# A change to a kernel

A Trainium2 kernel in raw Bass. Each change is traced through the code before it is run; then its result is given, and at the end why.

## The inputs

The reference program's inputs, by name, type and shape:

~~~text
L0_attn_x: float32 [2, 1024, 512]
L0_attn_log_decay: float32 [16]
L0_attn_Wq: float32 [512, 512]
L0_attn_Wk: float32 [512, 512]
L0_attn_Wv: float32 [512, 512]
L0_attn_Wo: float32 [512, 512]
L0_attn_Wg1: float32 [512, 32]
L0_attn_Wg2: float32 [32, 512]
L0_attn_norm_w: float32 [512]
L0_ffn_W1: float32 [2048, 512]
L0_ffn_W2: float32 [512, 2048]
L0_ffn_W3: float32 [2048, 512]
L1_attn_z: float32 [4, 512, 512]
L1_attn_W_bc: float32 [128, 512]
L1_attn_W_dt: float32 [512, 64]
L1_attn_b_dt: float32 [512]
L1_attn_A_log: float32 [512, 32]
L1_attn_D_param: float32 [512]
L1_ffn_w_gate_up: float32 [4096, 512]
L1_ffn_w_down: float32 [512, 2048]
~~~

## The kernel

This version passes the check below. Parts that the changes do not touch are left out, as marked.

~~~python
from contextlib import ExitStack
import concourse.bass as bass
from concourse import mybir
F32 = mybir.dt.float32
F32R = mybir.dt.float32r
BF16 = mybir.dt.bfloat16
ALU = mybir.AluOpType
ACT = mybir.ActivationFunctionType
P = 128
D = 512
KD = D // P
BATCH, SEQ = 2, 1024
TOK = BATCH * SEQ
TT = 512
NT = TOK // TT
TILES_PER_SEQ = SEQ // TT
HID = 2048
NH, HD = 16, 32
HPT = P // HD
CH = 128
CPT = TT // CH
NS = 32
RK = 64
# ... lines 24 to 27 left out
C_ID, C_MEAN, C_HEAD, C_HAD, C_DIFF, C_MASK, C_POS, C_BD = (i * P for i in range(8))
C_REV = 8 * P
C_M1, C_M2, C_EPS = C_REV + 1, C_REV + 2, C_REV + 3
# ... lines 31 to 33 left out
class Prog:
    def __init__(self, nc, ctx):
        self.nc, self.ctx = nc, ctx
    def sb(self, name, shape, dt=F32):
        return self.ctx.enter_context(self.nc.sbuf_tensor(name, shape, dt))
    def ps(self, name, shape, dt=F32):
        return self.ctx.enter_context(self.nc.psum_tensor(name, shape, dt))
    def sem(self, name):
        return self.nc.alloc_semaphore(name)
# ... lines 43 to 46 left out
def hadamard_phase(nc, const, w2n, aw_hi, aw_lo, w2h, cn, aw, x_dram, x, s_x):
    NC = HID // P
    STAGES = NC.bit_length() - 1
# ... lines 50 to 62 left out
        last = bufs[STAGES % 2]
# ... lines 64 to 66 left out
            def _(sp):
                sp.dma_start(a[:, :, :], w2n).then_inc(s_w2, 16)
                sp.dma_start(const[:, :], cn).then_inc(s_const, 16)
                for t in range(NT):
                    sp.dma_start(x[:, :, t * TT:(t + 1) * TT], x_dram[:, :, t * TT:(t + 1) * TT]).then_inc(s_x[t], 16)
                for i in range(4):
                    sp.wait_ge(s_lo, i)
                    sp.dma_start(aw_raw[:, 0], aw[i]).then_inc(s_aw, 16)
                for c in range(0, NC, 4):
                    sp.wait_ge(s_ev, c + 4)
                    sp.dma_start(w2h[:, c:c + 4, :], other[:, c:c + 4, :]).then_inc(s_out, 16)
                sp.wait_ge(s_out, 16 * (NC // 4))
            @block.vector
            def _(dve):
                dve.wait_ge(s_w2, 16)
                for s in range(STAGES):
                    h = 1 << s
                    src = bufs[s % 2][:, :, :].rearrange("p (g two h) d -> p g two (h d)", two=2, h=h)
                    dst = bufs[(s + 1) % 2][:, :, :].rearrange("p (g two h) d -> p g two (h d)", two=2, h=h)
                    if s:
                        dve.wait_ge(s_stage, 2 * s)
                    dve.tensor_tensor(dst[:, :, 0], src[:, :, 0], src[:, :, 1], ALU.add).then_inc(s_stage, 1)
                    dve.tensor_tensor(dst[:, :, 1], src[:, :, 0], src[:, :, 1], ALU.subtract).then_inc(s_stage, 1)
            @block.tensor
            def _(pe):
                pe.wait_ge(s_stage, 2 * STAGES)
                pe.wait_ge(s_const, 16)
                for c in range(NC):
                    if c >= 4:
                        pe.wait_ge(s_ev, c - 3)
                    pe.matmul(acc[:, c % 4], const[:, C_HAD:C_HAD + P], last[:, c, :]).then_inc(s_mm, 1)
            @block.scalar
            def _(act):
                for i in range(4):
                    act.wait_ge(s_aw, 16 * (i + 1))
                    act.copy(aw_hi[:, i], aw_raw[:, 0]).then_inc(s_hi, 1)
                for c in range(NC):
                    act.wait_ge(s_mm, c + 1)
                    act.mul(other[:, c, :], acc[:, c % 4], float(HID) ** -0.5).then_inc(s_ev, 1)
            @block.gpsimd
            def _(pool):
                for i in range(4):
                    pool.wait_ge(s_hi, i + 1)
                    pool.tensor_tensor(aw_lo[:, i], aw_raw[:, 0], aw_hi[:, i].bitcast(F32), ALU.subtract)\
                        .then_inc(s_lo, 1)
def attention_phase(nc, const, x, s_x, aw_hi, aw_lo, ld_tok, ld_feat, ld_cols, wg1_d, wg2_d, nw_d):
    with ExitStack() as ctx:
# ... lines 114 to 133 left out
        st = p.sb("state", [P, KD, CH])
# ... lines 135 to 144 left out
        s_dexp, s_dm = p.sem("decay_exp"), p.sem("decay_masked")
        s_xh, s_xl = p.sem("attn_xh"), p.sem("attn_xl")
        s_pj = p.sem("proj_done")
        s_at, s_dt = p.sem("proj_taken_by_act"), p.sem("proj_taken_by_dve")
# ... lines 149 to 161 left out
        TPS = TILES_PER_SEQ
# ... lines 163 to 166 left out
        with nc.Block() as block:
            @block.sync
            def _(sp):
                sp.dma_start(ldt, ld_tok).then_inc(s_sm, 16)
                sp.dma_start(ldf, ld_feat).then_inc(s_sm, 16)
                sp.dma_start(nw, nw_d).then_inc(s_sm, 16)
                sp.dma_start(kdec[:, :], ld_cols).then_inc(s_sm, 16)
                sp.dma_start(wg1[:, :, :], wg1_d).then_inc(s_sm, 16)
                sp.dma_start(wg2[:, :], wg2_d).then_inc(s_sm, 16)
            @block.tensor
            def _(pe):
                pe.wait_ge(s_sm, 96)
                def tile(b, u):
# ... lines 180 to 186 left out
                    def project(name, w, m):
                        out = bank(at[name] + m)
                        for k in range(KD):
                            mm = three_passes(pe, out, aw_hi[:, w, k, m * P:(m + 1) * P],
                                              aw_lo[:, w, k, m * P:(m + 1) * P],
                                              xh[:, k, :], xl[:, k, :], k == 0, k == KD - 1)
                        mm.then_inc(s_pj, 1)
# ... lines 194 to 198 left out
                    for c in range(CPT):
                        out = bank(at["v"] + c)
                        cs = slice(c * CH, (c + 1) * CH)
                        for k in range(KD):
                            mm = three_passes(pe, out, xh[:, k, cs], xl[:, k, cs],
# ... lines 204 to 206 left out
                    for k in range(KD):
                        mm = pe.matmul(g1_ps, wg1[:, k, :], x[:, k, bass.ts(t, TT)],
# ... lines 209 to 215 left out
                    for c in range(CPT):
                        out = bank(at["kT"] + c)
                        for m in range(KD):
                            mm = pe.transpose(out[:, m * P:(m + 1) * P], kT[:, m, c * CH:(c + 1) * CH],
                                              const[:, C_ID:C_ID + P])
                        mm.then_inc(s_pj, 1)
                    for c in range(CPT):
                        n = CPT * t + c
                        cs = slice(c * CH, (c + 1) * CH)
                        for j in range(HPT):
                            r = slice(j * HD, (j + 1) * HD)
                            pe.wait_ge(s_pr, HPT * n)
                            for m in range(KD):
                                mm = pe.matmul(scores[:, j, m, :], kT[r, m, cs], qT[r, m, cs])
# ... lines 230 to 238 left out
                        for m in range(KD):
                            mm = pe.matmul(u_ps[:, m, :], kd[:, c, m * P:(m + 1) * P], v[:, c, m * P:(m + 1) * P])
                        mm.then_inc(s_u, 1)
                        for j in range(HPT):
                            pe.wait_ge(s_pr, HPT * n + j + 1)
                            for m in range(KD):
                                h = m * HPT + j
                                mm = pe.matmul(o_ps[j * HD:(j + 1) * HD, m, :], v[:, c, h * HD:(h + 1) * HD],
# ... lines 247 to 260 left out
            def _(act):
                act.wait_ge(s_sm, 96)
                for j in range(HPT):
                    for m in range(KD):
                        h = m * HPT + j
                        act.activation(dmask[:, j, m, :], const[:, C_DIFF:C_DIFF + P], ACT.Exp,
                                       scale=ldt[:, h:h + 1]).then_inc(s_dexp, 1)
                for m in range(KD):
                    act.activation(qdec[:, m, :], const[:, C_POS:C_POS + P], ACT.Exp,
                                   scale=ldf[:, m:m + 1]).then_inc(s_dexp, 1)
                act.activation(kdec[:, :], kdec[:, :], ACT.Exp,
                               scale=const[:, C_REV:C_REV + 1]).then_inc(s_dexp, 1)
# ... lines 273 to 275 left out
                with act.Fori(0, NT) as t:
# ... lines 277 to 291 left out
                    for m in range(KD):
# ... lines 293 to 295 left out
                        act.activation(sd[:, m % 2], proj[:, (at["norm"] + m) % 2], ACT.Sqrt,
                                       bias=const[:, C_EPS:C_EPS + 1]).then_inc(s_at, 1)
# ... lines 298 to 300 left out
            def _(dve):
# ... lines 302 to 358 left out
                with dve.Fori(0, BATCH) as b:
                    dve.wait_ge(s_st, (SEQ // CH + 1) * b)
                    dve.memset(st[:, :, :], 0.0).then_inc(s_st, 1)
                    with dve.Fori(0, TPS) as u:
                        tile(b, u)
def layernorm_phase(nc, const, tag, x, xh=None, xl=None, out=None):
    with ExitStack() as ctx:
# ... lines 366 to 371 left out
        s_m, s_c, s_q, s_v, s_s, s_r, s_x, s_h, s_l, s_o = (p.sem(f"{tag}_{n}") for n in (
            "mean", "centred", "squares", "var", "sd", "rstd", "x", "hi", "lo", "stored"))
        with nc.Block() as block:
            def tiles(eng, stages):
                with eng.Fori(0, NT // 2) as i:
                    for stage in stages:
                        for s in range(2):
                            stage(2 * i + s, s, 2 * i)
            @block.tensor
            def _(pe):
                def means(t, s, done):
                    pe.wait_ge(s_c, done)
                    for k in range(KD):
                        mm = pe.matmul(mean[:, s], const[:, C_MEAN:C_MEAN + P], x[:, k, bass.ts(t, TT)],
                                       start=(k == 0), stop=(k == KD - 1))
                    mm.then_inc(s_m, 1)
                def variances(t, s, done):
                    pe.wait_ge(s_q, t + 1)
                    pe.wait_ge(s_s, done)
                    for k in range(KD):
                        mm = pe.matmul(var[:, s], const[:, C_MEAN:C_MEAN + P], sq[:, s, k, :],
                                       start=(k == 0), stop=(k == KD - 1))
                    mm.then_inc(s_v, 1)
                tiles(pe, [means, variances])
            @block.vector
            def _(dve):
                def centre(t, s, done):
                    dve.wait_ge(s_m, t + 1)
                    dve.wait_ge(s_x, done)
                    dve.wait_ge(s_q, done)
                    dve.tensor_tensor(xc[:, s], x[:, :, bass.ts(t, TT)],
                                      mean[:, s].unsqueeze(1).to_broadcast([P, KD, TT]),
                                      ALU.subtract).then_inc(s_c, 1)
                def scale(t, s, done):
                    dve.wait_ge(s_s, t + 1)
                    dve.reciprocal(sd[:, s], sd[:, s]).then_inc(s_r, 1)
                    dve.wait_ge(s_r, t + 1)
                    dve.tensor_tensor(x[:, :, bass.ts(t, TT)], xc[:, s],
                                      sd[:, s].unsqueeze(1).to_broadcast([P, KD, TT]), ALU.mult).then_inc(s_x, 1)
                tiles(dve, [centre, scale])
            @block.scalar
            def _(act):
                def square(t, s, done):
                    act.wait_ge(s_c, t + 1)
                    act.wait_ge(s_v, done)
                    act.activation(sq[:, s], xc[:, s], ACT.Square).then_inc(s_q, 1)
                def root(t, s, done):
                    act.wait_ge(s_v, t + 1)
                    act.wait_ge(s_x, done)
                    act.activation(sd[:, s], var[:, s], ACT.Sqrt, bias=const[:, C_EPS:C_EPS + 1]).then_inc(s_s, 1)
                def high(t, s, done):
                    act.wait_ge(s_x, t + 1)
                    act.copy(xh[:, :, bass.ts(t, TT)], x[:, :, bass.ts(t, TT)]).then_inc(s_h, 1)
                tiles(act, [square, root] + ([high] if xh is not None else []))
            if xh is not None:
                @block.gpsimd
                def _(pool):
                    with pool.Fori(0, NT) as t:
                        pool.wait_ge(s_h, t + 1)
                        pool.tensor_tensor(xl[:, :, bass.ts(t, TT)], x[:, :, bass.ts(t, TT)],
                                           xh[:, :, bass.ts(t, TT)].bitcast(F32), ALU.subtract).then_inc(s_l, 1)
            if out is not None:
                @block.sync
                def _(sp):
                    with sp.Fori(0, NT) as t:
                        sp.wait_ge(s_x, t + 1)
                        sp.dma_start(out[:, :, bass.ts(t, TT)], x[:, :, bass.ts(t, TT)]).then_inc(s_o, 16)
                    sp.wait_ge(s_o, 16 * NT)
def ffn_phase(nc, tag, x, xh, xl, w13_d, w2_d):
    with ExitStack() as ctx:
# ... lines 442 to 455 left out
        s_raw, s_wh, s_wl = (p.sem(f"{tag}_{n}") for n in ("w_in", "w_hi", "w_lo"))
        s_gu, s_s, s_h, s_hh, s_hl, s_y, s_add = (p.sem(f"{tag}_{n}") for n in (
            "gate_up_done", "silu_done", "h_done", "h_hi", "h_lo", "y_done", "y_added"))
        NQ = NT * HC
        with nc.Block() as block:
            @block.sync
            def _(sp):
                with sp.Fori(0, NG) as g:
                    sp.wait_ge(s_wl, 2 * g)
                    sp.dma_start(raw13[:, :, :, :].rearrange("p a k n -> p (a k n)"), w13_d[:, g, :]).then_inc(s_raw, 16)
                    sp.dma_start(raw2[:, :, :].rearrange("p c d -> p (c d)"), w2_d[:, g, :]).then_inc(s_raw, 16)
            @block.gpsimd
            def _(pool):
                with pool.Fori(0, NG // 2) as gp:
                    for slot in range(2):
                        g = gp * 2 + slot
                        pool.wait_ge(s_wh, 2 * g + 2)
                        pool.tensor_tensor(w13l[:, slot], raw13[:, :, :, :], w13h[:, slot].bitcast(F32),
                                           ALU.subtract).then_inc(s_wl, 1)
                        pool.tensor_tensor(w2l[:, slot], raw2[:, :, :], w2h[:, slot].bitcast(F32),
                                           ALU.subtract).then_inc(s_wl, 1)
            @block.tensor
            def _(pe):
                def gate_up(g, t, c, slot):
                    q = (g * NT + t) * HC + c
                    pe.wait_ge(s_h, q + 1)
                    for a, out in ((0, gate), (1, up)):
                        for k in range(KD):
                            cs = slice(c * P, (c + 1) * P)
                            mm = three_passes(pe, out[:, c], w13h[:, slot, a, k, cs], w13l[:, slot, a, k, cs],
                                              xh[:, k, bass.ts(t, TT)], xl[:, k, bass.ts(t, TT)],
                                              k == 0, k == KD - 1)
                    mm.then_inc(s_gu, 1)
                def down(g, t, c, slot):
                    q = (g * NT + t) * HC + c
                    pe.wait_ge(s_hl, q + 1)
                    if c == 0:
                        pe.wait_ge(s_add, g * NT + t)
                    for m in range(KD):
                        ms = slice(m * P, (m + 1) * P)
                        mm = three_passes(pe, y[:, m], w2h[:, slot, c, ms], w2l[:, slot, c, ms],
                                          hh[:, c], hl[:, c], c == 0, c == HC - 1)
                    mm.then_inc(s_y, 1)
                def tile(g, t, slot, before):
                    gate_up(g, t, 0, slot)
                    if before is not None:
                        down(*before)
                    gate_up(g, t, 1, slot)
                    down(g, t, 0, slot)
# ... lines 505 to 517 left out
            def _(act):
                def split(g, slot):
                    act.wait_ge(s_raw, 32 * g + 32)
                    act.wait_ge(s_y, HC + NQ * (g - 1) if not isinstance(g, int) or g else 0)
                    act.copy(w13h[:, slot], raw13[:, :, :, :]).then_inc(s_wh, 1)
                    act.copy(w2h[:, slot], raw2[:, :, :]).then_inc(s_wh, 1)
                def tile(g, t):
                    for c in range(HC):
                        q = (g * NT + t) * HC + c
                        act.wait_ge(s_gu, q + 1)
                        act.wait_ge(s_h, q + 1)
                        act.activation(sg[:, c], gate[:, c], ACT.Silu).then_inc(s_s, 1)
                        act.wait_ge(s_h, q + HC + 1)
                        act.wait_ge(s_y, q + 1)
                        act.copy(hh[:, c], h[:, c]).then_inc(s_hh, 1)
                def groups(gp, last):
                    for slot in range(2):
# ... lines 535 to 538 left out
                        with act.Fori(1, NT) as t:
                            tile(g, t)
                split(0, 0)
                with act.Fori(0, NG // 2 - 1) as gp:
                    groups(gp, False)
                groups(NG // 2 - 1, True)
            @block.vector
            def _(dve):
                dve.sem_inc(s_h, HC)
                dve.sem_inc(s_y, HC)
                def hidden(g, t, c):
                    q = (g * NT + t) * HC + c
                    dve.wait_ge(s_s, q + 1)
                    dve.tensor_tensor(h[:, c], sg[:, c], up[:, c], ALU.mult).then_inc(s_h, 1)
                    dve.wait_ge(s_h, q + HC + 1)
                    dve.wait_ge(s_hh, q + 1)
                    dve.wait_ge(s_y, q + 1)
                    dve.tensor_tensor(hl[:, c], h[:, c], hh[:, c].bitcast(F32), ALU.subtract).then_inc(s_hl, 1)
                def add(g, t):
                    dve.wait_ge(s_y, HC + (g * NT + t + 1) * HC)
                    dve.tensor_tensor(x[:, :, bass.ts(t, TT)], x[:, :, bass.ts(t, TT)], y[:, :, :],
                                      ALU.add).then_inc(s_add, 1)
                def tile(g, t, before):
                    hidden(g, t, 0)
                    if before is not None:
                        dve.wait_ge(s_add, before[0] * NT + before[1])
                        add(*before)
                    hidden(g, t, 1)
                def groups(gp, first):
                    for slot in range(2):
                        g = gp * 2 + slot
                        tile(g, 0, None if first and slot == 0 else (g - 1, NT - 1))
                        with dve.Fori(1, NT) as t:
                            tile(g, t, (g, t - 1))
                groups(0, True)
# ... lines 574 to 790 stand in the diff
    s_x = [nc.alloc_semaphore(f"x_in{t}") for t in range(NT)]
    with ExitStack() as ctx:
        p = Prog(nc, ctx)
        const = p.sb("const", [P, CW])
        x = p.sb("x", [P, KD, TOK])
        with ExitStack() as attn:
            q = Prog(nc, attn)
            aw_hi = q.sb("attn_w_hi_sb", [P, 4, KD, D], F32R)
            aw_lo = q.sb("attn_w_lo_sb", [P, 4, KD, D], F32R)
            hadamard_phase(nc, const, w2n, aw_hi, aw_lo, w2h, cn, aw, x_d, x, s_x)
            attention_phase(nc, const, x, s_x, aw_hi, aw_lo, ld_tok, ld_feat, ld_cols, wg1_d, wg2_d, nw_d)
        with ExitStack() as parts:
            q = Prog(nc, parts)
            xh, xl = q.sb("x_hi0", [P, KD, TOK], F32R), q.sb("x_lo0", [P, KD, TOK], F32R)
# ... lines 805 to 811 stand in the diff
            layernorm_phase(nc, const, "ln2", x, xh, xl)
            ffn_phase(nc, "ffn1", x, xh, xl, w13b, w2b)
        layernorm_phase(nc, const, "ln3", x, out=out)
def kernel(**inputs):
    import ml_dtypes
    import numpy as np
    import concourse.bacc as bacc
    from concourse.bass_utils import run_bass_kernel_spmd
    def rows(w):
        return np.ascontiguousarray(w.reshape(w.shape[0] // P, P, w.shape[1]).transpose(1, 0, 2))
    def grouped(w1t, w3t):
        both = np.stack([rows(w1t), rows(w3t)], axis=1).reshape(P, 2, KD, NG, GW)
        return np.ascontiguousarray(both.transpose(0, 3, 1, 2, 4)).reshape(P, NG, 2 * KD * GW)
    n = {k: np.asarray(v) for k, v in inputs.items()}
    f = np.float32
    i = np.arange(P)
    const = np.zeros((P, CW), f)
    const[:, C_ID:C_ID + P] = np.eye(P)
    const[:, C_MEAN:C_MEAN + P] = 1.0 / D
    const[:, C_HEAD:C_HEAD + P] = (i[:, None] // HD == i[None] // HD) / HD
    had = np.ones((1, 1))
    while len(had) < P:
        had = np.block([[had, had], [had, -had]])
    const[:, C_HAD:C_HAD + P] = had
    const[:, C_DIFF:C_DIFF + P] = np.maximum(i[None] - i[:, None], 0)
# ... lines 837 to 840 left out
    const[:, C_M1] = -(i >= NS).astype(f)
    const[:, C_M2] = -(i >= 2 * NS).astype(f)
    const[:, C_EPS] = EPS
    sel = np.zeros((3 * NS, NS, P), ml_dtypes.bfloat16)
    for s in range(NS):
        sel[s::NS, s] = 1
    ld = n["L0_attn_log_decay"]
    wbc = n["L1_attn_W_bc"].T
    wb, wc = wbc[:, RK:RK + NS], wbc[:, RK + NS:]
    arrays = {
        "x_t": rows(n["L0_attn_x"].reshape(TOK, D).T),
        "const": const,
        "w2a_t": rows(n["L0_ffn_W2"].T),
        "attn_w": np.stack([rows(n[f"L0_attn_{w}"]) for w in ("Wq", "Wk", "Wv", "Wo")]),
        "ld_tok": np.ascontiguousarray(np.broadcast_to(ld, (P, NH))),
        "ld_feat": np.ascontiguousarray(np.repeat(ld, HD).reshape(KD, P).T),
        "ld_cols": np.ascontiguousarray(np.broadcast_to(np.repeat(ld, HD), (P, D))),
        "wg1": rows(n["L0_attn_Wg1"]),
        "wg2": np.ascontiguousarray(n["L0_attn_Wg2"]),
# ... lines 860 to 866 stand in the diff
        "w13b": grouped(n["L1_ffn_w_gate_up"][:HID].T, n["L1_ffn_w_gate_up"][HID:].T),
        "w2b": rows(n["L1_ffn_w_down"].T).reshape(P, NG, HC * D),
    }
    nc = bacc.Bacc("TRN2", target_bir_lowering=False, num_devices=1)
    args = [nc.dram_tensor(f"in_{k}", a.shape, mybir.dt.from_np(a.dtype), kind="ExternalInput").ap()
            for k, a in arrays.items()]
    out = nc.dram_tensor("out_t", (P, KD, TOK), F32, kind="ExternalOutput").ap()
    program(nc, *args, out)
    r = run_bass_kernel_spmd(nc, [{f"in_{k}": a for k, a in arrays.items()}], core_ids=[0])
    got = r.results[0]["out_t"]
    return np.ascontiguousarray(got.transpose(2, 1, 0)).reshape(BATCH, SEQ, D)
~~~

## The check

Each version is built for the chip and then run in the instruction-level simulator with its race detector on. The run must end, and the outputs must be finite and agree with the reference within bounds. A version can fail by a data race, a semaphore race, a deadlock, NaN or inf, wrong values, a read of memory that it has not written, or a refusal by the build. The simulator fills memory that was never written with NaN and refuses most reads of bytes that still belong to an earlier tile. The race detector takes semaphore waits and drains, with what follows from them, as order. Queue order serves between TensorE's matmuls and transposes, except in the row-tile case below; on another engine it does not order a compute instruction's write after an earlier compute instruction's read, whatever the distance. It also counts as data races, when nothing orders them, two engines on one PSUM bank and 32-partition quadrant, reads included; two matmuls from different row tiles of one tiling mode into one bank and quadrant; and two Pool instructions in which different Q7 cores both read or both write the same 16 partitions, the cores being counted from each operand's start partition. A wait on an engine's compute instruction covers its earlier compute instructions. Most reads of SBUF or PSUM bytes last written under another tensor's name are refused, padding included.

## Change 1, to the kernel above

~~~diff
--- before.py
+++ after.py
@@ -574,217 +574,283 @@
                 with dve.Fori(1, NG // 2) as gp:
                     groups(gp, False)
                 add(NG - 1, NT - 1)
-def scan_phase(nc, const, x, sel_d, wbc_d, wdt_d, fp_d):
-    HALVES, HF = 2, KD // 2
+def scan_prepare_phase(nc, const, x, sel, feat, a, delta, du, parts, sel_d, wbc_d, wdt_d, fp_d):
     with ExitStack() as ctx:
         p = Prog(nc, ctx)
-        sel = p.sb("selectors", [3 * NS, NS, P], BF16)
-        wbc = p.sb("w_bc", [P, KD, RK + 6 * NS])
+        bdt = feat[:, 0:KD]
+        wbc = p.sb("w_bc", [P, KD, 2, P])
         wdt = p.sb("w_dt", [RK, D])
-        feat = p.sb("scan_feat", [P, 2 * KD])
-        bdt, dpar = feat[:, 0:KD], feat[:, KD:2 * KD]
-        a = p.sb("a_neg", [P, KD, NS])
-        rank = p.sb("rank", [RK, TT])
-        soft = p.sb("soft", [P, KD, TT])
-        delta = p.sb("delta", [P, KD, TT])
-        du = p.sb("du", [P, KD, TT])
-        bc_hi = p.sb("bc_hi", [3 * NS, 2, TT], BF16)
-        bc_r = p.sb("bc_rest", [3 * NS, 2, TT])
-        parts = p.sb("bc_parts", [3 * NS, 2, TT], BF16)
-        bs = p.sb("b_spread", [P, 2, TT])
-        db = p.sb("d_b", [P, 2, HF, TT])
-        hs = p.sb("h_states", [P, 2, HF, TT])
-        hc = p.sb("h_times_c", [P, 2, HF, TT])
-        hlast = p.sb("h_last", [P, KD, NS])
-        tmp = p.sb("y_tmp", [P, TT])
-        b_ps = p.ps("b_ps", [P, 2, TT])
-        c_ps = p.ps("c_ps", [P, 2, TT])
-        da = p.ps("decay", [P, HF, TT])
-        y = p.ps("scan_y", [P, HF, TT])
-        names = ("in", "a", "rank_mm", "rank", "bc_mm", "split", "dt_mm", "abs", "relu", "soft", "delta", "du",
-                 "b_mm", "c_mm", "b_spread", "decay", "db", "h", "hlast", "hc", "ysum", "ytmp", "yout", "zero")
-        (s_in, s_a, s_rm, s_r, s_bm, s_sp, s_dm, s_ab, s_re, s_so, s_de, s_du, s_b, s_c, s_bs, s_da, s_db,
-         s_h, s_hl, s_hc, s_y, s_yt, s_yo, s_z) = (p.sem(f"scan_{n}") for n in names)
-        STEPS = HALVES * NS
-        TPS = TILES_PER_SEQ
-        SPLIT = 5
-        def steps(eng, t, body, after_half=None):
-            for half in range(HALVES):
-                for n in range(2):
-                    body(STEPS * t + NS * half + n, n, half, n, n == 0)
-                with eng.Fori(1, NS // 2) as i:
-                    for u in range(2):
-                        body(STEPS * t + NS * half + 2 * i + u, u, half, 2 * i + u, False)
-                if after_half:
-                    after_half(half)
+        rank = p.sb("rank", [RK, 2, TT])
+        soft = p.sb("soft", [P, 2, KD, TT])
+        bc_hi = p.sb("bc_hi", [3 * NS, 2, 2, TT], BF16)
+        bc_r = p.sb("bc_rest", [3 * NS, 2, 2, TT])
+        bc = p.ps("bc_rank", [P, 2, 2, TT])
+        dt = p.ps("dt", [P, KD, TT])
+        s_in, s_a, s_bc, s_r, s_dt, s_ab, s_re, s_so, s_de, s_du, s_sp, s_pt = (p.sem(f"prep_{n}") for n in (
+            "in", "a", "bc_mm", "rank", "dt_mm", "abs", "relu", "soft", "delta", "du", "split", "parts"))
+        RH = RK // 2
+        def tiles(eng, stages):
+            with eng.Fori(0, NT // 2) as i:
+                for stage in stages:
+                    for s in range(2):
+                        stage(2 * i + s, s, 2 * i)
         with nc.Block() as block:
             @block.sync
             def _(sp):
-                sp.dma_start(sel[:, :, :], sel_d).then_inc(s_in, 16)
-                sp.dma_start(wbc[:, :, :], wbc_d).then_inc(s_in, 16)
+                sp.dma_start(wbc[:, :, :, :], wbc_d).then_inc(s_in, 16)
                 sp.dma_start(wdt[:, :], wdt_d).then_inc(s_in, 16)
                 sp.dma_start(feat[:, :], fp_d[:, 0:2 * KD]).then_inc(s_in, 16)
                 sp.dma_start(a[:, :, :], fp_d[:, 2 * KD:].rearrange("p (k n) -> p k n", k=KD)).then_inc(s_in, 16)
+                sp.dma_start(sel[:, :, :], sel_d).then_inc(s_in, 16)
+                sp.wait_ge(s_in, 80)
             @block.tensor
             def _(pe):
                 pe.wait_ge(s_in, 80)
-                with pe.Fori(0, NT) as t:
-                    pe.wait_ge(s_yo, HF * HALVES * t)
-                    for k in range(KD):
-                        mm = pe.matmul(y[0:RK, 0], wbc[:, k, 0:RK], x[:, k, bass.ts(t, TT)],
-                                       start=(k == 0), stop=(k == KD - 1))
-                    mm.then_inc(s_rm, 1)
-                    pe.wait_ge(s_h, HF * STEPS * t + HF)
+                def project(t, s, done):
+                    pe.wait_ge(s_r, 2 * done)
+                    pe.wait_ge(s_sp, 2 * done)
                     for i in range(2):
                         for k in range(KD):
-                            cs = slice(RK + 3 * NS * i, RK + 3 * NS * (i + 1))
-                            mm = pe.matmul(da[0:3 * NS, i], wbc[:, k, cs], x[:, k, bass.ts(t, TT)],
+                            mm = pe.matmul(bc[:, s, i], wbc[:, k, i, :], x[:, k, bass.ts(t, TT)],
                                            start=(k == 0), stop=(k == KD - 1))
-                        mm.then_inc(s_bm, 1)
-                    pe.wait_ge(s_r, t + 1)
-                    for m in range(KD):
-                        if m < 2:
-                            pe.wait_ge(s_r, t + 1)
-                        else:
-                            pe.wait_ge(s_re, KD * t + m - 1)
-                        pe.matmul(y[:, m % 2], wdt[:, m * P:(m + 1) * P], rank[:, :]).then_inc(s_dm, 1)
-                    def sum_states(s, slot, start):
-                        pe.wait_ge(s_hc, s + 3)
-                        for f in range(HF):
-                            mm = pe.matmul(y[:, f], const[:, C_ID:C_ID + P], hc[:, slot, f, :],
-                                           start=start, stop=True, skip_group_check=True)
-                        mm.then_inc(s_y, 1)
-                    def body(s, slot, half, n, first):
-                        pe.wait_ge(s_bs, s + 1)
-                        if first:
-                            pe.wait_ge(s_sp, SPLIT * t + SPLIT)
-                        pe.matmul(b_ps[:, slot], sel[:, n, :], parts[:, 0, :]).then_inc(s_b, 1)
-                        pe.wait_ge(s_hc, s + 1)
-                        pe.matmul(c_ps[:, slot], sel[:, n, :], parts[:, 1, :]).then_inc(s_c, 1)
-                        if first:
-                            return
-                        if isinstance(n, int) and n == 1:
-                            if half == 0:
-                                pe.wait_ge(s_re, KD * t + KD)
-                            pe.wait_ge(s_yo, HF * (HALVES * t + half))
-                        sum_states(s - 1, 1 - slot, isinstance(n, int) and n == 1)
-                    def tail(half):
-                        sum_states(STEPS * t + NS * (half + 1) - 1, 1, False)
-                    steps(pe, t, body, tail)
+                        mm.then_inc(s_bc, 1)
+                def step_size(t, s, done):
+                    pe.wait_ge(s_r, 2 * t + 2)
+                    for m in range(KD):
+                        pe.wait_ge(s_re, KD * t + m + 1 if s else KD * t + m)
+                        pe.matmul(dt[:, m], wdt[:, m * P:(m + 1) * P], rank[:, s]).then_inc(s_dt, 1)
+                tiles(pe, [project, step_size])
             @block.scalar
             def _(act):
                 act.wait_ge(s_in, 80)
                 act.activation(a[:, :, :], a[:, :, :], ACT.Exp).then_inc(s_a, 1)
                 act.wait_ge(s_a, 1)
                 act.mul(a[:, :, :], a[:, :, :], -1.0).then_inc(s_a, 1)
+                def ranks(t, s, done):
+                    act.wait_ge(s_bc, 2 * t + 2)
+                    act.wait_ge(s_dt, KD * done)
+                    for i in range(2):
+                        act.copy(rank[i * RH:(i + 1) * RH, s], bc[P - RH:P, s, i]).then_inc(s_r, 1)
+                def magnitude(t, s, done):
+                    act.wait_ge(s_de, done)
+                    for m in range(KD):
+                        act.wait_ge(s_dt, KD * t + m + 1)
+                        act.activation(soft[:, s, m, :], dt[:, m], ACT.Abs, bias=bdt[:, m:m + 1]).then_inc(s_ab, 1)
+                def exponent(t, s, done):
+                    act.wait_ge(s_ab, KD * t + KD)
+                    act.activation(soft[:, s], soft[:, s], ACT.Exp, scale=-1.0).then_inc(s_so, 1)
+                def logarithm(t, s, done):
+                    act.wait_ge(s_so, 2 * done + s + 1)
+                    act.activation(soft[:, s], soft[:, s], ACT.Ln, bias=1.0).then_inc(s_so, 1)
+                tiles(act, [ranks, magnitude, exponent, logarithm])
                 act.wait_ge(s_a, 2)
-                with act.Fori(0, NT) as t:
-                    act.wait_ge(s_rm, t + 1)
-                    act.copy(rank[:, :], y[0:RK, 0]).then_inc(s_r, 1)
-                    act.wait_ge(s_de, t)
-                    for m in range(KD):
-                        act.wait_ge(s_dm, KD * t + m + 1)
-                        act.activation(soft[:, m, :], y[:, m % 2], ACT.Abs, bias=bdt[:, m:m + 1]).then_inc(s_ab, 1)
-                    act.wait_ge(s_ab, KD * t + KD)
-                    act.activation(soft[:, :, :], soft[:, :, :], ACT.Exp, scale=-1.0).then_inc(s_so, 1)
-                    act.wait_ge(s_so, 2 * t + 1)
-                    act.activation(soft[:, :, :], soft[:, :, :], ACT.Ln, bias=1.0).then_inc(s_so, 1)
-                    act.wait_ge(s_du, t + 1)
-                    act.wait_ge(s_sp, SPLIT * t + SPLIT)
-                    def body(s, slot, half, n, first):
-                        act.wait_ge(s_b, s + 1)
-                        act.wait_ge(s_db, s + 1)
-                        act.copy(bs[:, slot], b_ps[:, slot]).then_inc(s_bs, 1)
-                        for f in range(HF):
-                            act.wait_ge(s_h, HF * s + f + 1)
-                            act.activation(da[:, f], delta[:, HF * half + f, :], ACT.Exp,
-                                           scale=a[:, HF * half + f, bass.ds(n, 1)]).then_inc(s_da, 1)
-                        act.wait_ge(s_h, HF * s + 2 * HF)
-                        act.copy(hlast[:, HF * half:HF * (half + 1), bass.ds(n, 1)],
-                                 hs[:, slot, :, TT - 1:TT]).then_inc(s_hl, 1)
-                    steps(act, t, body)
+            @block.vector
+            def _(dve):
+                dve.memset(parts[:, :, NT * TT:], 0.0).then_inc(s_pt, 1)
+                def first(t, s, done):
+                    dve.wait_ge(s_r, 2 * t + 2)
+                    dve.wait_ge(s_pt, done + 1)
+                    dve.tensor_copy(bc_hi[:, s], bc[0:3 * NS, s]).then_inc(s_sp, 1)
+                def first_rest(t, s, done):
+                    dve.wait_ge(s_sp, 2 * done + s + 1)
+                    dve.scalar_tensor_tensor(out=bc_r[:, s], in0=bc_hi[:, s], scalar=const[0:3 * NS, C_M1:C_M1 + 1],
+                                             in1=bc[0:3 * NS, s], op0=ALU.mult, op1=ALU.add).then_inc(s_sp, 1)
+                def second(t, s, done):
+                    dve.wait_ge(s_sp, 2 * done + s + 3)
+                    dve.tensor_copy(bc_hi[:, s], bc_r[:, s]).then_inc(s_mid, 1)
+                def second_rest(t, s, done):
+                    dve.wait_ge(s_mid, t + 1)
+                    dve.scalar_tensor_tensor(out=bc_r[:, s], in0=bc_hi[:, s], scalar=const[0:3 * NS, C_M2:C_M2 + 1],
+                                             in1=bc_r[:, s], op0=ALU.mult, op1=ALU.add).then_inc(s_rest, 1)
+                def third(t, s, done):
+                    dve.wait_ge(s_rest, t + 1)
+                    dve.tensor_copy(parts[:, :, bass.ts(t, TT)], bc_r[:, s]).then_inc(s_pt, 1)
+                def positive(t, s, done):
+                    for m in range(KD):
+                        dve.wait_ge(s_ab, KD * t + m + 1)
+                        dve.tensor_scalar(delta[:, m, bass.ts(t, TT)], dt[:, m], bdt[:, m:m + 1], 0.0,
+                                          ALU.add, ALU.max).then_inc(s_re, 1)
+                def softplus(t, s, done):
+                    dve.wait_ge(s_re, KD * t + KD)
+                    dve.wait_ge(s_so, 2 * done + s + 3)
+                    dve.tensor_tensor(delta[:, :, bass.ts(t, TT)], delta[:, :, bass.ts(t, TT)], soft[:, s],
+                                      ALU.add).then_inc(s_de, 1)
+                s_mid, s_rest = p.sem("prep_mid"), p.sem("prep_rest")
+                tiles(dve, [first, first_rest, second, second_rest, positive, third, softplus])
             @block.gpsimd
             def _(pool):
-                pool.sem_inc(s_bs, 2)
-                pool.sem_inc(s_db, 2)
                 with pool.Fori(0, NT) as t:
-                    pool.wait_ge(s_du, t + 1)
-                    def body(s, slot, half, n, first):
-                        pool.wait_ge(s_bs, s + 3)
-                        pool.wait_ge(s_hl, s + 1)
-                        pool.tensor_tensor(db[:, slot], du[:, HF * half:HF * (half + 1), :],
-                                           bs[:, slot].unsqueeze(1).to_broadcast([P, HF, TT]),
-                                           ALU.mult).then_inc(s_db, 1)
-                    steps(pool, t, body)
+                    pool.wait_ge(s_de, t + 1)
+                    pool.tensor_tensor(du[:, :, bass.ts(t, TT)], delta[:, :, bass.ts(t, TT)],
+                                       x[:, :, bass.ts(t, TT)], ALU.mult).then_inc(s_du, 1)
+def scan_phase(nc, const, x, sel, feat, a, delta, du, parts):
+    HF = KD // 2
+    SEGS = TILES_PER_SEQ * 2
+    Q = 4
+    with ExitStack() as ctx:
+        p = Prog(nc, ctx)
+        dpar = feat[:, KD:2 * KD]
+        bs = p.sb("b_spread", [P, Q, TT])
+        db = p.sb("d_b", [P, Q, HF, TT])
+        hs = p.sb("h_states", [P, 2, HF, TT])
+        hc = p.sb("h_times_c", [P, 2, HF, TT])
+        hlast = p.sb("h_last", [P, KD, NS])
+        tmp = p.sb("y_tmp", [P, HF, TT])
+        b_ps = p.ps("b_ps", [P, 2, TT])
+        c_ps = p.ps("c_ps", [P, 2, TT])
+        da = p.ps("decay", [P, HF, TT])
+        y = p.ps("scan_y", [P, HF, TT])
+        names = ("b_mm", "c_mm", "b_spread", "decay", "db", "h", "hlast", "hc", "ysum", "ytmp", "yout", "zero")
+        s_b, s_c, s_bs, s_da, s_db, s_h, s_hl, s_hc, s_y, s_yt, s_yo, s_z = (p.sem(f"scan_{n}") for n in names)
+        C_BS, C_DB, C_H, C_HL, C_HC = 2, Q, Q * HF, 2, 2
+        class Step:
+            def __init__(self, b, seg, n, known):
+                self.b, self.seg, self.n, self.known = b, seg, n, known
+                self.s = SEGS * NS * b + NS * seg + n
+                self.half = seg % 2
+                self.t = TILES_PER_SEQ * b + seg // 2
+            def after(self, k):
+                if self.known and self.n + k >= NS:
+                    return Step(self.b, self.seg + 1, self.n + k - NS, True)
+                return Step(self.b, self.seg, self.n + k, self.known)
+        def steps(eng, b, seg, body):
+            def some(i, known):
+                for u in range(Q):
+                    body(Step(b, seg, Q * i + u, known), u)
+            some(0, True)
+            with eng.Fori(1, NS // Q - 1) as i:
+                some(i, False)
+            some(NS // Q - 1, True)
+        with nc.Block() as block:
+            @block.tensor
+            def _(pe):
+                def spread_b(st, u):
+                    pe.wait_ge(s_bs, st.s - 2 + 1 + C_BS)
+                    pe.matmul(b_ps[:, u % 2], sel[:, st.n, :], parts[:, 0, bass.ts(st.t, TT)]).then_inc(s_b, 1)
+                def spread_c(st, u):
+                    pe.wait_ge(s_hc, st.s - 2 + 1 + C_HC)
+                    pe.matmul(c_ps[:, u % 2], sel[:, st.n, :], parts[:, 1, bass.ts(st.t, TT)]).then_inc(s_c, 1)
+                def sum_states(s, u, start):
+                    pe.wait_ge(s_hc, s + 1 + C_HC)
+                    for f in range(HF):
+                        mm = pe.matmul(y[:, f], const[:, C_ID:C_ID + P], hc[:, u % 2, f, :],
+                                       start=start, stop=True, skip_group_check=True)
+                    mm.then_inc(s_y, 1)
+                def body(st, u):
+                    if not (st.known and st.n == 0):
+                        start = st.known and st.n == 1
+                        if start:
+                            pe.wait_ge(s_yo, HF * (SEGS * st.b + st.seg))
+                        sum_states(st.s - 1, u - 1, start)
+                    spread_c(st.after(1), u + 1)
+                    spread_b(st.after(Q), u)
+                zero = Step(0, 0, 0, True)
+                spread_c(zero, 0)
+                for k in range(Q):
+                    spread_b(zero.after(k), k)
+                with pe.Fori(0, BATCH) as b:
+                    for seg in range(SEGS):
+                        steps(pe, b, seg, body)
+                        sum_states(SEGS * NS * b + NS * (seg + 1) - 1, 1, False)
+            @block.scalar
+            def _(act):
+                def take_b(st, u):
+                    act.wait_ge(s_b, st.s + 1)
+                    act.wait_ge(s_db, st.s - Q + 1 + C_DB)
+                    act.copy(bs[:, u % Q], b_ps[:, u % 2]).then_inc(s_bs, 1)
+                def decays(st, f):
+                    m = HF * st.half + f
+                    act.wait_ge(s_h, HF * (st.s - 1) + f + 1 + C_H)
+                    act.wait_ge(s_bs, C_BS)
+                    act.activation(da[:, f], delta[:, m, bass.ts(st.t, TT)], ACT.Exp,
+                                   scale=a[:, m, bass.ds(st.n, 1)]).then_inc(s_da, 1)
+                def keep(s, u, half, n):
+                    act.wait_ge(s_h, HF * s + HF + C_H)
+                    act.copy(hlast[:, HF * half:HF * (half + 1), bass.ds(n, 1)],
+                             hs[:, u % 2, :, TT - 1:TT]).then_inc(s_hl, 1)
+                def body(st, u):
+                    decays(st, 0)
+                    take_b(st.after(2), u + 2)
+                    decays(st, 1)
+                    if not (st.known and st.n == 0):
+                        keep(st.s - 1, u - 1, st.half, st.n - 1)
+                zero = Step(0, 0, 0, True)
+                for k in range(2):
+                    take_b(zero.after(k), k)
+                with act.Fori(0, BATCH) as b:
+                    for seg in range(SEGS):
+                        steps(act, b, seg, body)
+                        keep(SEGS * NS * b + NS * (seg + 1) - 1, 1, seg % 2, NS - 1)
+            @block.gpsimd
+            def _(pool):
+                pool.sem_inc(s_bs, C_BS)
+                pool.sem_inc(s_db, C_DB)
+                def body(st, u):
+                    pool.wait_ge(s_bs, st.s + 1 + C_BS)
+                    pool.wait_ge(s_h, HF * (st.s - Q + 1) + C_H)
+                    pool.wait_ge(s_db, C_DB)
+                    pool.tensor_tensor(db[:, u], du[:, HF * st.half:HF * (st.half + 1), bass.ts(st.t, TT)],
+                                       bs[:, u].unsqueeze(1).to_broadcast([P, HF, TT]),
+                                       ALU.mult).then_inc(s_db, 1)
+                with pool.Fori(0, BATCH) as b:
+                    for seg in range(SEGS):
+                        steps(pool, b, seg, body)
             @block.vector
             def _(dve):
-                dve.sem_inc(s_hl, 2)
-                dve.sem_inc(s_hc, 2)
-                dve.sem_inc(s_h, HF)
-                def tile(b, u):
-                    t = b * TPS + u
-                    dve.wait_ge(s_bm, 2 * t + 2)
-                    dve.wait_ge(s_y, STEPS * t)
-                    src = da[0:3 * NS, :, :]
-                    dve.tensor_copy(bc_hi[:, :, :], src).then_inc(s_sp, 1)
-                    dve.wait_ge(s_sp, SPLIT * t + 1)
-                    dve.scalar_tensor_tensor(out=bc_r[:, :, :], in0=bc_hi[:, :, :], scalar=const[0:3 * NS, C_M1:C_M1 + 1],
-                                             in1=src, op0=ALU.mult, op1=ALU.add).then_inc(s_sp, 1)
-                    dve.wait_ge(s_sp, SPLIT * t + 2)
-                    dve.tensor_copy(bc_hi[:, :, :], bc_r[:, :, :]).then_inc(s_sp, 1)
-                    dve.wait_ge(s_sp, SPLIT * t + 3)
-                    dve.scalar_tensor_tensor(out=bc_r[:, :, :], in0=bc_hi[:, :, :], scalar=const[0:3 * NS, C_M2:C_M2 + 1],
-                                             in1=bc_r[:, :, :], op0=ALU.mult, op1=ALU.add).then_inc(s_sp, 1)
-                    dve.wait_ge(s_sp, SPLIT * t + 4)
-                    dve.tensor_copy(parts[:, :, :], bc_r[:, :, :]).then_inc(s_sp, 1)
-                    dve.wait_ge(s_da, HF * STEPS * t)
-                    for m in range(KD):
-                        dve.wait_ge(s_ab, KD * t + m + 1)
-                        dve.tensor_scalar(delta[:, m, :], y[:, m % 2], bdt[:, m:m + 1], 0.0, ALU.add, ALU.max)\
-                           .then_inc(s_re, 1)
-                    dve.wait_ge(s_re, KD * t + KD)
-                    dve.wait_ge(s_so, 2 * t + 2)
-                    dve.tensor_tensor(delta[:, :, :], delta[:, :, :], soft[:, :, :], ALU.add).then_inc(s_de, 1)
-                    dve.wait_ge(s_de, t + 1)
-                    dve.wait_ge(s_db, STEPS * t)
-                    dve.tensor_tensor(du[:, :, :], delta[:, :, :], x[:, :, bass.ts(t, TT)], ALU.mult).then_inc(s_du, 1)
+                dve.sem_inc(s_hl, C_HL)
+                dve.sem_inc(s_hc, C_HC)
+                dve.sem_inc(s_h, C_H)
+                def scan(st, u, f):
+                    m = HF * st.half + f
+                    dve.wait_ge(s_da, HF * st.s + f + 1)
+                    dve.tensor_tensor_scan(hs[:, u % 2, f, :], da[:, f], db[:, u, f, :],
+                                           hlast[:, m, bass.ds(st.n, 1)], ALU.mult, ALU.add).then_inc(s_h, 1)
+                def times_c(s, u):
+                    dve.wait_ge(s_h, HF * s + HF + C_H)
+                    dve.wait_ge(s_c, s + 1)
+                    dve.tensor_tensor(hc[:, u % 2], hs[:, u % 2],
+                                      c_ps[:, u % 2].unsqueeze(1).to_broadcast([P, HF, TT]),
+                                      ALU.mult).then_inc(s_hc, 1)
+                def leave(b, seg):
+                    done = SEGS * b + seg
+                    dve.wait_ge(s_y, NS * (done + 1))
+                    for f in range(HF):
+                        m = HF * (seg % 2) + f
+                        xt = x[:, m, bass.ts(TILES_PER_SEQ * b + seg // 2, TT)]
+                        dve.wait_ge(s_yo, HF * done)
+                        dve.scalar_tensor_tensor(out=tmp[:, f], in0=xt, scalar=dpar[:, m:m + 1], in1=y[:, f],
+                                                 op0=ALU.mult, op1=ALU.add).then_inc(s_yt, 1)
+                    for f in range(HF):
+                        m = HF * (seg % 2) + f
+                        xt = x[:, m, bass.ts(TILES_PER_SEQ * b + seg // 2, TT)]
+                        dve.wait_ge(s_yt, HF * done + f + 1)
+                        dve.tensor_tensor(xt, xt, tmp[:, f], ALU.add).then_inc(s_yo, 1)
+                def body(st, u):
+                    dve.wait_ge(s_db, st.s + 1 + C_DB)
+                    dve.wait_ge(s_hl, st.s - 1 + C_HL)
+                    dve.wait_ge(s_hc, st.s - 1 + C_HC)
+                    scan(st, u, 0)
+                    if not (st.known and st.n == 0):
+                        if not (st.known and st.n == 1 and st.seg == 0):
+                            dve.wait_ge(s_y, st.s - 2)
+                        else:
+                            dve.wait_ge(s_y, SEGS * NS * st.b)
+                        times_c(st.s - 1, u - 1)
+                    scan(st, u, 1)
+                    if st.known and st.n == 1 and st.seg > 0:
+                        leave(st.b, st.seg - 1)
+                with dve.Fori(0, BATCH) as b:
+                    dve.wait_ge(s_hl, SEGS * NS * b + C_HL)
+                    dve.memset(hlast[:, :, :], 0.0).then_inc(s_z, 1)
                     dve.wait_ge(s_z, b + 1)
-                    dve.wait_ge(s_hl, STEPS * t + 2)
-                    def body(s, slot, half, n, first):
-                        dve.wait_ge(s_db, s + 3)
-                        dve.wait_ge(s_hl, s + 1)
-                        dve.wait_ge(s_hc, s + 1)
-                        for f in range(HF):
-                            m = HF * half + f
-                            dve.wait_ge(s_da, HF * s + f + 1)
-                            dve.tensor_tensor_scan(hs[:, slot, f, :], da[:, f], db[:, slot, f, :],
-                                                   hlast[:, m, bass.ds(n, 1)], ALU.mult, ALU.add).then_inc(s_h, 1)
-                        dve.wait_ge(s_h, HF * s + 2 * HF)
-                        dve.wait_ge(s_c, s + 1)
-                        if first:
-                            dve.wait_ge(s_y, s)
-                        else:
-                            dve.wait_ge(s_y, s - 1)
-                        dve.tensor_tensor(hc[:, slot], hs[:, slot],
-                                          c_ps[:, slot].unsqueeze(1).to_broadcast([P, HF, TT]),
-                                          ALU.mult).then_inc(s_hc, 1)
-                    def leave(half):
-                        dve.wait_ge(s_y, STEPS * t + NS * (half + 1))
-                        for f in range(HF):
-                            m = HF * half + f
-                            i = (HALVES * t + half) * HF + f
-                            xt = x[:, m, bass.ts(t, TT)]
-                            dve.wait_ge(s_yo, i)
-                            dve.scalar_tensor_tensor(out=tmp[:, :], in0=xt, scalar=dpar[:, m:m + 1], in1=y[:, f],
-                                                     op0=ALU.mult, op1=ALU.add).then_inc(s_yt, 1)
-                            dve.wait_ge(s_yt, i + 1)
-                            dve.tensor_tensor(xt, xt, tmp[:, :], ALU.add).then_inc(s_yo, 1)
-                    steps(dve, t, body, leave)
-                with dve.Fori(0, BATCH) as b:
-                    dve.wait_ge(s_hl, STEPS * TPS * b + 2)
-                    dve.memset(hlast[:, :, :], 0.0).then_inc(s_z, 1)
-                    with dve.Fori(0, TPS) as u:
-                        tile(b, u)
+                    for seg in range(SEGS):
+                        if seg >= 2:
+                            dve.wait_ge(s_hl, SEGS * NS * b + NS * (seg - 1) + C_HL)
+                        steps(dve, b, seg, body)
+                        last = SEGS * NS * b + NS * (seg + 1) - 1
+                        dve.wait_ge(s_y, last - 1)
+                        times_c(last, 1)
+                    leave(b, SEGS - 1)
 def program(nc, x_d, cn, w2n, aw, ld_tok, ld_feat, ld_cols, wg1_d, wg2_d, nw_d, w13a, sel_d, wbc_d, wdt_d,
             fp_d, w13b, w2b, out):
     w2h = nc.dram_tensor("w2_hadamard", (P, HID // P, D), F32, kind="Internal").ap()
@@ -805,7 +871,15 @@
             layernorm_phase(nc, const, "ln0", x, xh, xl)
             ffn_phase(nc, "ffn0", x, xh, xl, w13a, w2h.rearrange("p (g c) d -> p g (c d)", g=NG))
         layernorm_phase(nc, const, "ln1", x)
-        scan_phase(nc, const, x, sel_d, wbc_d, wdt_d, fp_d)
+        with ExitStack() as scan:
+            q = Prog(nc, scan)
+            sel = q.sb("selectors", [3 * NS, NS, P], BF16)
+            feat = q.sb("scan_feat", [P, 2 * KD])
+            a = q.sb("a_neg", [P, KD, NS])
+            delta, du = q.sb("delta", [P, KD, TOK]), q.sb("delta_x", [P, KD, TOK])
+            bc_parts = q.sb("bc_parts", [3 * NS, 2, TOK + TT], BF16)
+            scan_prepare_phase(nc, const, x, sel, feat, a, delta, du, bc_parts, sel_d, wbc_d, wdt_d, fp_d)
+            scan_phase(nc, const, x, sel, feat, a, delta, du, bc_parts)
         with ExitStack() as parts:
             q = Prog(nc, parts)
             xh, xl = q.sb("x_hi1", [P, KD, TOK], F32R), q.sb("x_lo1", [P, KD, TOK], F32R)
@@ -860,7 +934,8 @@
         "norm_w": np.ascontiguousarray(n["L0_attn_norm_w"].reshape(KD, P).T),
         "w13a": grouped(n["L0_ffn_W1"].T, n["L0_ffn_W3"].T),
         "selectors": sel,
-        "wbc": rows(np.concatenate([wbc[:, :RK], wb, wb, wb, wc, wc, wc], axis=1)),
+        "wbc": rows(np.concatenate([wb, wb, wb, wbc[:, :RK // 2], wc, wc, wc, wbc[:, RK // 2:RK]], axis=1))
+        .reshape(P, KD, 2, P),
         "wdt": np.ascontiguousarray(n["L1_attn_W_dt"].T),
         "scan_feat": np.concatenate([n["L1_attn_b_dt"].reshape(KD, P).T, n["L1_attn_D_param"].reshape(KD, P).T,
                                      rows(n["L1_attn_A_log"]).reshape(P, KD * NS)], axis=1),
~~~

### Trace

1. The diff by hunk.
 - `scan_phase` is split. `scan_prepare_phase` has `wbc` `[P,KD,2,P]`, double-slot `rank`, `soft`, `bc_hi`, `bc_r`, PSUM `bc` (4 banks) and `dt` (4 banks), and twelve `prep_` semaphores plus `s_mid`, `s_rest`.
 - The new `scan_phase` has `bs`, `db` with Q=4 slots, `hs`, `hc` with 2, PSUM `b_ps`, `c_ps`, `da`, `y` (2 banks each), and twelve semaphores offset by `C_*`.
 - `program` allocates `sel`, `feat`, `a`, `delta`, `du`, `bc_parts` outside both phases.
 - The host packs `wbc` as [wb×3, 32 rank columns | wc×3, 32 rank columns].

2. Space, in bytes per partition. `delta` and `du` take 4·2048·4 = 32768 each; `x` 32768; `bc_parts` 2·2560·2 = 10240; `sel` 8192; `a` 512; `const` about 4.1 KiB. Subtotal about 121.5 KB. Prepare adds `wbc` 4096, `wdt` 2048, `rank` 4096, `soft` 16384, `bc_hi` 4096, `bc_r` 8192: about 160 KB. Scan adds `bs` 8192, `db` 16384, `hs` 8192, `hc` 8192, `hlast` 512, `tmp` 4096: about 167 KB. Both stay under 208 KiB. PSUM is 8 banks in each phase.

3. Prepare, TensorE. `project` for t=0,1 writes `bc[:, s, i]`, with waits `s_r >= 2*done` and `s_sp >= 2*done`. Does `s_sp` cover the readers? `first` and `first_rest` each increment once per tile, so 2 per tile and 4 per pair; at done=2 the wait is 4. Rank copies are 2 per tile, again 4. Closed. In `step_size`, tile t=0 writes `dt[:, m]` after `s_re >= m`. At t=0, m=0 the wait is 0; at t=1 it is `4+m+1`, although reuse of bank m needs only m+1 of tile 0. Since `s_re` counts `positive`, can t=1, m=0 ever see 5? `s_re` reaches 4 from tile 0; the fifth increment is `positive(1)` m=0, which needs `s_ab >= 5`, which needs `s_dt >= 5`, produced by this matmul itself.

4. The conditional must be parsed: `KD * t + m + 1 if s else KD * t + m`. With s=1, t=1, m=0 the value is 5. Reuse by tile 1 needs tile 0's `s_re` of m+1, that is `KD*(t-1)+m+1` = 1. Does anything else increment `s_re`? In the prepare phase only `positive` has `.then_inc(s_re, 1)`, and no `sem_inc(s_re, ...)` is printed. The whole function stands in the diff with no omitted lines, so the count is complete.

5. The cycle is run by hand. TensorE: `project(0)`, `project(1)`, then `step_size(0)`: `s_r >= 2`; m=0 waits `s_re >= 0` and issues; m=1 waits `s_re >= 1`; m=2 waits 2; m=3 waits 3. VectorE order is `first(0)`, `first(1)`, `first_rest`, `second`, `second_rest`, then `positive(0)`, whose m=0 waits `s_ab >= 1`. ScalarE does `ranks(0)`, `ranks(1)`, then `magnitude(0)` m=0 on `s_dt >= 1`. Thus tile 0 proceeds: `dt` 1, `ab` 1, `re` 1, and on to `dt` 4, `ab` 4, `re` 4. Then `step_size(1)`: `s_r >= 4` holds and m=0 waits `s_re >= 5`.

6. Who could give the fifth? After `positive(0)`, VectorE begins `positive(1)` m=0, waiting `s_ab >= 5`. ScalarE, after `magnitude(0)`, runs `magnitude(1)`: `s_de >= 0` holds, then m=0 waits `s_dt >= 5`. `s_dt` is 4, and its fifth increment is the matmul held by `s_re >= 5`. The three wait on each other in a ring. GpSimd waits `s_de >= 1`, which needs `softplus(0)`, queued behind `positive(1)` and `third`. No engine outside the ring touches these semaphores.

7. Could the loop variables alter this? `tiles` calls `stage(2 * i + s, s, 2 * i)`, so in the first trip the arguments are (0,0,0) and (1,1,0); `t` is `2*i+1` for s=1, and `KD*t+m+1` is `8i+5+m`. `s` is a Python integer, so `if s` chooses the first arm. At i=0, m=0 that is 5, against a reachable total of 4. The stall is on every schedule.

8. Anything failing before it? `ranks` copies `bc[96:128, s, i]` to `rank[0:32]` and `rank[32:64]`; input and output start at quadrant boundaries. `bc` bank (s,i) is read by ScalarE in quadrant 3 and by VectorE in quadrants 0–2 (`bc[0:3*NS]`). `first` waits `s_r >= 2*t+2`, and the PE is done by then. The Trainium skill says accesses of different quadrants in one bank run clean. PE `project(1)` uses the other slot's banks. Closed for conflicts.

9. VectorE split chain, first trip: `first(0)` `s_sp`=1, `first(1)` 2; `first_rest(0)` waits 1, `first_rest(1)` waits 2, giving 4; `second(0)` waits 3, `second(1)` waits 4; `second_rest` waits `s_mid` 1 and 2. `s_pt` starts at 1 from the padding memset, so `first` at done=0 passes. The memset writes `parts[:, :, 2048:]`, 512 columns per part, in bounds. Each wait is met and each value comes from one ordered queue. Closed.

10. Operands ahead of the stall: the `wbc` DMA matches the host shape `(P, KD, 2, P)`; five DMAs total 80 on `s_in`, and TensorE and ScalarE wait for 80. VectorE reads `bdt` only after `s_ab`, which follows ScalarE's `s_in` wait. `scalar_tensor_tensor` takes one PSUM tensor, `bc`, the other inputs being SBUF. `s_mid` is assigned before `tiles(dve, ...)` runs the closures, so no name error. Nothing here stops the build or the run earlier.

11. The later phase, briefly. `spread_b(st.after(Q))` for the last segment of a batch names seg 4, t = `TILES_PER_SEQ*b+2`, at most 4, so columns 2048–2559 of `parts`, which are the zeroed padding. Its `s` index runs on into the next batch. `s_yo` at segment start waits `HF*(SEGS*b+seg)`, while `leave(seg-1)` follows the scans of n=1. These are reached only if prepare ends.

12. Weighing: the ring in steps 5–6 is certain on every schedule: `s_re >= 5` on TensorE, `s_dt >= 5` on ScalarE, `s_ab >= 5` on VectorE. No race or unwritten read was found on the way. The forecast is a deadlock in the prepare phase at the second tile of the first pair, seen as a stalled simulator or as a cycle found sooner.

Verdict before the run: it deadlocks (chance of passing: 4 in 100).

### Result

The version deadlocked.

~~~text
DeadlockException: Deadlock detected!
simulate(): machine quiescent with 10 timeline(s) still parked — deadlock:
  Core 0: PE waits for DVE, DVE waits for ACT, ACT waits for PE.
  The program has branches, so an instruction said to be still to come may never run.
  Core 0: PE is stuck at I-3269 (Matmult, kernel.py:621): prep_relu (Sem174) is 4 and must be >= 5. DVE I-3423 (TensorScalarPtr, kernel.py:671) adds 1 on each pass of its loop, and DVE is stuck in that loop at I-10271; 7 more instructions would add to it.
  Core 0: DVE is stuck at I-10271 (FusedRegOps, just before kernel.py:671): prep_abs (Sem173) is 4 and must be >= 5. ACT I-3321 (Activation, kernel.py:638) adds 1 on each pass of its loop, and ACT is stuck in that loop at I-3340; 7 more instructions would add to it.
  Core 0: ACT is stuck at I-3340 (Activation, kernel.py:638): prep_dt_mm (Sem172) is 4 and must be >= 5. PE I-3246 (Matmult, kernel.py:621) adds 1 on each pass of its loop, and PE is stuck in that loop at I-3269; 7 more instructions would add to it.
  Core 0: SP is stuck at I-3551 (EventSemaphore, just after kernel.py:604): barrier_Pool_Activation_PE_DVE_SP_release (Sem97) is 0 and must be >= 1. PL I-3554 (EventSemaphore) would add 4, but comes 7 instructions after I-10278, where PL is stuck; 4 more instructions would add to it.
  Core 0: PL is stuck at I-10278 (FusedRegOps, just before kernel.py:684): prep_delta (Sem176) is 0 an
~~~

## Trying a fix

Steps 3 to 7 found it. The message shows PE waiting for `prep_relu` 5 at 4, DVE for `prep_abs` 5 at 4, and ACT for `prep_dt_mm` 5 at 4. The odd tile must count the previous tile: `KD * (t - 1) + m + 1`. The Pool line is cut.

~~~diff
--- before.py
+++ after.py
@@ -618,5 +618,5 @@
                     pe.wait_ge(s_r, 2 * t + 2)
                     for m in range(KD):
-                        pe.wait_ge(s_re, KD * t + m + 1 if s else KD * t + m)
+                        pe.wait_ge(s_re, KD * (t - 1) + m + 1 if s else KD * t + m)
                         pe.matmul(dt[:, m], wdt[:, m * P:(m + 1) * P], rank[:, s]).then_inc(s_dt, 1)
                 tiles(pe, [project, step_size])
~~~

At t=1 the waits become 1 to 4, all supplied by `positive(0)`, whose reads also follow the ACT read of the same `dt` bank. So reuse stays ordered and the ring opens. The even arm stays and never goes negative. Recounting the scan's waits for slots, `hlast` and `y` found each supplied and each reuse covered. The main risk is a fault in that larger phase, which the stall hid, but a pass is likelier. Chance of passing: 86 in 100.

The patched version passed the check.

The run confirms that the new odd-tile threshold opens the ring and that the scan phase behind it passes the check; the patched version was not run on a chip. The patch cures the fault and gives up nothing of the change. The even arm, `KD * t + m`, still asks for more than reuse of bank `m`: from `m` = 1 on it also waits for the same tile's earlier `positive` reads. That is harmless here, but could be loosened.

## Why change 1 failed

The rule that decides comes from the code: a wait must not ask for a count that needs an increment which depends on the waiting engine's own work after that wait. Before the change the two-bank `pe.wait_ge(s_re, KD * t + m - 1)`, for `m` of 2 or 3, asked for the read of product `m - 2`, whose matmul had already been issued. A chip would stall in the same way: the Trainium skill, page "Debugging Trainium Hangs", lists unsatisfiable semaphore waits as a cause (not run on a chip).

The trace in hindsight. The forecast before the first run was right, by the true cause, and steps 3 to 6 decided it. Step 7's general value 8i+5+m recounts correctly, as do the `s_sp` counts and the space sums. Two statements off the deciding path are too broad. Step 1 has all twelve scan semaphores offset by `C_*`, but only `s_bs`, `s_db`, `s_h`, `s_hl` and `s_hc` are. Step 11 puts the tile after a batch's last segment in the padding, which holds only for `b` = 1: for `b` = 0 it is tile 2, columns 1024 to 1535, the first tile of the next batch. The first run settled that the kernel built and reached the ring, but ended in prepare. The patched version then passed the whole check, the later phase included.

To carry over. When a loop is reordered or its buffers are shared in a new way, recount each wait, for every slot, against the increments possible before the instruction it holds, since a threshold of the current tile can wait on itself.
